# A change to a kernel

A Trainium2 kernel in raw Bass. Each change is traced through the code before it is run; then its result is given, and at the end why.

## The inputs

From the reference program:

~~~python
kernel_name = 'mk_seq_postln_d1_jaxref_r8_4b2c8f'
~~~

The reference program's inputs, by name, type and shape:

~~~text
L0_attn_hidden: float32 [4, 1024, 128]
L0_attn_norm1_w: float32 [128]
L0_attn_norm2_w: float32 [128]
L0_attn_g_wq: float32 [128, 128]
L0_attn_g_kv_down: float32 [128, 32]
L0_attn_g_k_up: float32 [32, 32]
L0_attn_g_v_up: float32 [32, 32]
L0_attn_g_wo: float32 [128, 128]
L0_attn_l_wq: float32 [128, 128]
L0_attn_l_wk: float32 [128, 32]
L0_attn_l_wv: float32 [128, 32]
L0_attn_l_wo: float32 [128, 128]
L0_ffn_sg_w: float32 [256, 128]
L0_ffn_su_w: float32 [256, 128]
L0_ffn_sd_w: float32 [128, 256]
L0_ffn_router_w: float32 [8, 128]
L0_ffn_routing_bias: float32 [8]
L0_ffn_wg: float32 [8, 256, 128]
L0_ffn_wu: float32 [8, 256, 128]
L0_ffn_wd: float32 [8, 128, 256]
~~~

## The kernel

This version passes the check below. Parts that the changes do not touch are left out, as marked.

~~~python
from contextlib import ExitStack
import concourse.bass as bass
from concourse import mybir
F32 = mybir.dt.float32
U32 = mybir.dt.uint32
BF16 = mybir.dt.bfloat16
ALU = mybir.AluOpType
ACT = mybir.ActivationFunctionType
AX = mybir.AxisListType
P = 128
D = 128
HEADS, GROUPS, HD = 16, 4, 8
REP = HEADS // GROUPS
B, S = 4, 1024
TPB = S // P
TILES = B * TPB
WINDOW = 32
CT = 4
CN = CT * P
CHUNKS = TILES // CT
QK = (HEADS + GROUPS) * HD
KV = GROUPS * HD
PROJ = QK + KV
PARTS = 3
# ... lines 25 to 27 left out
EXPERTS, FF = 8, 256
# ... lines 29 to 32 left out
BANK = 512
# ... lines 34 to 36 left out
def pair_count(c, par):
    return (c - par) * 8 + (AHEAD + 1) * 16
def prime(engine, semaphore, per):
    engine.nop().then_inc(semaphore, AHEAD * per)
def nth(steps, name):
    return steps.index(name) + 1
BATCH_CHUNKS = TPB // CT
PREPARE = [(0, "square"), (1, "sum"), (2, "invert"), (3, "refine"), (4, "scale", 0), (6, "scale", 1),
           (5, "turn_tokens", 0), (6, "move_tokens", 0), (7, "turn_tokens", 1), (8, "move_tokens", 1),
           (9, "project", 0, 0), (10, "rotate", 0, 0), (11, "project", 0, 1), (12, "rotate", 0, 1),
           (13, "project", 1, 0), (14, "rotate", 1, 0), (15, "project", 1, 1), (16, "rotate", 1, 1)]
for _c in range(2):
    PREPARE += [(13 + 4 * _c + _n, _stage, _c) for _n, _stage in enumerate(
        ("add", "square_heads", "sum_heads", "invert_heads", "normalise", "part1", "rest", "part23"))]
    PREPARE += [(21 + 4 * _c + 2 * _h + _n, _stage, _c, _h) for _h in range(2)
# ... lines 52 to 59 stand in the diff
def slots_of_run(run):
    slots = []
    if run >= B:
        for qt in range(TPB):
            slots.append([("full", run, qt, qt, g, g * BANK) for g in range(3)])
            last = [("full", run, qt, qt, 3, 0)]
            if qt:
# ... lines 67 to 77 stand in the diff
    x, ident, ident_bf, eps, q_dram, k_dram = (
        st[k] for k in ("x", "ident", "ident_bf", "rms_eps", "q_dram", "k_dram"))
    slots, first_slot = [], []
# ... lines 81 to 87 stand in the diff
    q_of = lambda it: it[1] * TPB + it[2]
    last_of = {}
# ... lines 90 to 95 stand in the diff
    run_weighed = [weighed_upto[first_slot[run + 1] - 1] for run in range(RUNS)]
# ... lines 97 to 103 stand in the diff
        pool_upto.append(sum(len(m) for m in pool_masks.values()))
        dve_upto.append(len(dve_masks))
    turn_step, free_step = [], 0
    for q in range(QTILES):
# ... lines 108 to 125 stand in the diff
        def sb(name, shape, dt=F32):
            return ctx.enter_context(nc.sbuf_tensor(name, shape, dt))
        def ps(name, shape, dt=F32):
            return ctx.enter_context(nc.psum_tensor(name, shape, dt))
        def sem(name):
            return ctx.enter_context(nc.semaphore(name))
        def two(name, shape, dt=F32):
# ... lines 133 to 151 stand in the diff
        squares = sb("squares", [P, 2 * CT * QK])
        sqh = [squares[:, c * CT * QK:(c + 1) * CT * QK] for c in range(2)]
        sq = squares[:, 0:TPB * D].rearrange("p (t d) -> p t d", d=D)
        hs, hi, head_spare = (sb(n, [P, CT * QK // HD]) for n in ("hs", "hi", "head_spare"))
        part = [sb(f"part{i}", [P, CT * QK], BF16) for i in range(PARTS)]
        zq, zk = two("zq", [P, PARTS, CN], BF16), two("zk", [PARTS * KV, CN], BF16)
        masks_made, values, rows_cleared = sem("masks_made"), sem("values"), sem("rows_cleared")
        corners = [sem(f"corners{p}") for p in range(2)]
        stacks = [sem(f"stacks{p}") for p in range(2)]
        stored = [sem(f"stored{p}") for p in range(2)]
        scored, exped, masked, masked_dve, weighed = (
            sem(n) for n in ("scored", "exped", "masked", "masked_dve", "weighed"))
        post, sums_out, sums_turned, heads_turned, y_ready = (
            sem(n) for n in ("post", "sums_out", "sums_turned", "heads_turned", "y_ready"))
# ... lines 166 to 174 stand in the diff
        def post_value(q, name):
            return q * len(POST) + nth(POST, name)
        def chunk_of(unit, c):
            return unit * BATCH_CHUNKS + c
        def rope_value(k, h, name):
            return (2 * k + h) * len(ROPE) + nth(ROPE, name)
        def norm_value(k, name):
            return k * len(NORM) + nth(NORM, name)
        def heads(ap):
            return ap.rearrange("p (n d) -> p n d", d=HD)
        def tiles_of(unit, c=None):
            first = unit % B * TPB
            return slice(first, first + TPB) if c is None else slice(first + c * CT, first + (c + 1) * CT)
        def at_every_step(attend, stages):
            for step in STEPS_ALL:
                attend(step)
                for unit, name, *where in beside.get(step, []):
                    if name in stages:
                        stages[name](unit, *where)
        block = ctx.enter_context(nc.Block())
        @block.sync
# ... lines 196 to 202 stand in the diff
                sp.dma_start(k_dram[unit, :, part_of], zk[c][:]).then_inc(stored[c], 16)
            def load_stacks(run):
                par = run % 2
                for s in stored:
                    sp.wait_ge(s, 32 * (run + 1))
                if run >= 2:
                    sp.wait_ge(weighed, run_weighed[run - 2])
                for i in range(PARTS):
                    for j in range(PARTS):
# ... lines 212 to 214 left out
                        sp.dma_start(ks[par][rows, :, :], k_dram[run, j * KV:(j + 1) * KV].rearrange(
                            "(g d) n -> d g n", d=HD)).then_inc(stacks[par], 16)
            def copy_corners(run):
                sp.wait_ge(values, run + 1)
                for g in range(GROUPS):
                    sp.dma_start(vc[run % 2][g * WINDOW:(g + 1) * WINDOW, :, g, :],
                                 va[run % 2][P - WINDOW:P, :, g, :]).then_inc(corners[run % 2], 16)
            def load_experts():
                for name in ("weights", "w_router", "bias", "rank", "multiples", "numbers"):
                    source = st["expert_ins"][name]
                    sp.dma_start(st[name][:], source if len(source.shape) > 1 else source.partition_broadcast(P)
                                 ).then_inc(st["experts_loaded"], 16)
# ... lines 227 to 240 stand in the diff
        @block.gpsimd
        def _(pool):
            def scale(unit, c):
                k = chunk_of(unit, c)
                pool.wait_ge(summed, SUM * (unit + 1))
                after(pool, xt_turned, k)
                pool.tensor_tensor(xn[:], x[:, tiles_of(unit, c), :],
                                   rstd[:, c * CT:(c + 1) * CT].unsqueeze(2).to_broadcast([P, CT, D]),
                                   ALU.mult).then_inc(xn_ready, 1)
            def add(unit, c):
                k = chunk_of(unit, c)
# ... lines 252 to 259 stand in the diff
                pool.wait_ge(rope, rope_value(chunk_of(run, 1), 1, "values"))
                if run >= 2:
                    pool.wait_ge(weighed, run_weighed[run - 2])
                if run >= B + 2:
                    pool.wait_ge(corners[par], GROUPS * 16 * ((run - B) // 2))
                pool.tensor_copy(va[par][:, :, :, 0:HD],
                                 v_all[:, tiles_of(run), :].rearrange("p t (g d) -> p t g d", d=HD)
                                 ).then_inc(values, 1)
# ... lines 268 to 272 left out
                                   pattern=[[1, P]], channel_multiplier=-1).then_inc(masks_made, 1)
            pool.wait_ge(masks_made, 5)
            pool.affine_select(out=window[:], in_=window[:], compare_op=ALU.is_ge, fill=0.0, base=WINDOW - 1,
                               pattern=[[-1, P]], channel_multiplier=1).then_inc(masks_made, 1)
            for g in range(GROUPS):
                pool.wait_ge(masks_made, 6 + g)
                rows = edge[g * WINDOW:(g + 1) * WINDOW, :]
# ... lines 280 to 286 stand in the diff
                    n = step - 1
                    pool.wait_ge(exped, n + 1)
# ... lines 289 to 300 stand in the diff
                if unit < B:
# ... lines 302 to 308 stand in the diff
                after(act, xn_ready, 2 * unit)
                act.activation(rstd[:], mean[:], ACT.Ln).then_inc(logged, 1)
                act.wait_ge(logged, unit + 1)
                act.activation(rstd[:], rstd[:], ACT.Exp, scale=-0.5).then_inc(inverted, 1)
            def move_tokens(unit, c):
# ... lines 314 to 345 stand in the diff
                        act.wait_ge(weighed, tile_weighed[q])
                        act.wait_ge(sums_turned, q - 1)
                        act.activation(sums[q % 2][:], ps_v[:], ACT.Copy).then_inc(sums_out, 1)
# ... lines 349 to 362 stand in the diff
            def sum_squares(unit):
                dve.wait_ge(squared, unit + 1)
                dve.tensor_reduce(mean[:], sq, AX.X, ALU.add).then_inc(summed, 1)
                dve.wait_ge(summed, SUM * unit + 1)
                dve.tensor_scalar(mean[:], mean[:], 1.0 / D, RMS_EPS, ALU.mult, ALU.add).then_inc(summed, 1)
            def refine(value, of, spare, semaphore, done):
                steps = [(dve.tensor_tensor, spare, value, value, ALU.mult),
# ... lines 370 to 372 left out
                for n, (instruction, *operands) in enumerate(steps):
                    if n:
                        dve.wait_ge(semaphore, done + n)
                    instruction(*operands).then_inc(semaphore, 1)
            def refine_tokens(unit):
                dve.wait_ge(inverted, unit + 1)
                refine(rstd[:], mean[:], spare[:], summed, SUM * unit + 2)
            def rotate(unit, c, h):
                k = chunk_of(unit, c)
                dve.wait_ge(projected, 2 * k + h + 1)
# ... lines 383 to 389 stand in the diff
                cols = slice(2 * h * QK, 2 * (h + 1) * QK)
                cs = cos[:, tile:tile + 2, :].unsqueeze(2).to_broadcast([P, 2, QK // HD, HD])
                dve.tensor_tensor(tcos[:, cols].rearrange("p (t h d) -> p t h d", t=2, d=HD),
                                  pq.rearrange("p t (h d) -> p t h d", d=HD), cs, ALU.mult).then_inc(rope, 1)
                out = tsin[:, cols].rearrange("p (t h i two) -> p t h i two", t=2, i=HD // 2, two=2)
                sn = sin[:, tile:tile + 2, :].rearrange("p t (i two) -> p t i two", two=2)
                for to in range(2):
                    dve.tensor_tensor(out[:, :, :, :, to], half[:, :, :, :, 1 - to],
# ... lines 398 to 404 stand in the diff
                dve.tensor_reduce(hs[:], heads(sqh[c]), AX.X, ALU.add).then_inc(norm, 1)
                dve.wait_ge(norm, norm_value(k, "head_sum"))
                dve.tensor_scalar(hs[:], hs[:], 1.0 / HD, RMS_EPS, ALU.mult, ALU.add).then_inc(norm, 1)
            def normalise(unit, c):
                k = chunk_of(unit, c)
                dve.wait_ge(head_inverted, k + 1)
                refine(hi[:], hs[:], head_spare[:], norm, norm_value(k, "head_mean"))
                dve.wait_ge(norm, norm_value(k, "head_scale"))
# ... lines 413 to 425 stand in the diff
                dve.tensor_copy(sums[q % 2][:], ps_v[:]).then_inc(sums_out, 1)
            def heads_of(q):
                dve.wait_ge(sums_turned, q + 1)
                by_group = ps_m[:].rearrange("p r (g v) -> p r g v", v=VW)
                dve.reciprocal(rden[:], by_group[:, :, :, HD]).then_inc(post, 1)
                dve.wait_ge(post, post_value(q, "denominators"))
                dve.tensor_tensor(on[:].rearrange("p g r d -> p r g d"), by_group[:, :, :, 0:HD],
                                  rden[:].unsqueeze(3).to_broadcast([P, REP, GROUPS, HD]),
                                  ALU.mult).then_inc(post, 1)
            def move_heads(q):
                dve.wait_ge(heads_turned, q + 1)
                dve.tensor_copy(ot[:], ps_m[:, 0, :]).then_inc(post, 1)
            def add_tokens(q):
                dve.wait_ge(y_ready, q + 1)
                at_tile = q % TILES
                tile = x[:, at_tile:at_tile + 1, :]
                dve.tensor_tensor(tile, tile, ps_m[:, 1:2, :], ALU.add).then_inc(post, 1)
            def mask_slot(n):
# ... lines 444 to 450 stand in the diff
            work = {}
            for q in range(QTILES):
                work.setdefault(turn_step[q] + 2, []).append((0, add_tokens, q))
                if q < B * TPB:
                    work.setdefault(last_of[q] + PV_LAG, []).append((2, sums_of, q))
                work.setdefault(turn_step[q], []).append((3, heads_of, q))
                work.setdefault(turn_step[q] + 1, []).append((3, move_heads, q))
            for n in dve_masks:
                work.setdefault(n + 1, []).append((1, mask_slot, n))
            def attend(step):
# ... lines 461 to 520 stand in the diff
                last.then_inc(scored, 1)
            def weigh(m):
                run = slots[m][0][1]
                par = run % 2
                if m == first_slot[run]:
                    pe.wait_ge(values, run + 1)
                    if run >= B:
                        pe.wait_ge(corners[par], GROUPS * 16 * ((run - B) // 2 + 1))
                pe.wait_ge(exped, m + 1)
                if m in pool_masks:
                    pe.wait_ge(masked, pool_upto[m])
                if m in dve_masks:
                    pe.wait_ge(masked_dve, dve_upto[m])
                for it in slots[m]:
                    kind, _, qt, kt, g, at_col = it
                    q = q_of(it)
                    first = kt == qt
                    if first and g == 0:
# ... lines 539 to 556 stand in the diff
            def turn_heads(q):
                pe.wait_ge(post, post_value(q, "heads"))
                pe.transpose(ps_m[:, 0, :], on[:].rearrange("p g r d -> p (g r d)"), ident[:]
                             ).then_inc(heads_turned, 1)
            def project_heads(q):
# ... lines 562 to 567 stand in the diff
                    project_heads(turn_at[step - 2])
                if 0 <= step < N:
                    score(step)
                if 0 <= step - PV_LAG < N:
                    weigh(step - PV_LAG)
                if step in turn_at:
                    turn_sums(turn_at[step])
# ... lines 575 to 579 left out
HT = TILES // HALVES
# ... lines 581 to 587 left out
RING = 4
# ... lines 589 to 594 left out
def at_every_step(engine, work, load=None, take=None):
    step = STEPS[0]
    while step in STEPS:
        if step in LOOPS:
            if load:
                load(step, 0)
            with engine.Fori(0, LOOPS[step]) as i:
                if take:
                    take(step)
                t = engine.snap(i * RING)
                for k in range(RING):
                    work(step + k, t)
                if load:
                    load(step + RING, t)
            step += RING * LOOPS[step]
        else:
            work(step, 0)
            step += 1
def at(table, step, after=0):
    return [c for c, begin in table.items() if begin + after == step]
def expert_phase(nc, ins, out, st):
    x, ident = st["x"], st["ident"]
# ... lines 617 to 625 left out
    with ExitStack() as ctx:
        def sb(name, shape, dt=F32):
            return ctx.enter_context(nc.sbuf_tensor(name, shape, dt))
        def ps(name, shape, dt=F32):
            return ctx.enter_context(nc.psum_tensor(name, shape, dt))
        def sem(name):
            return ctx.enter_context(nc.semaphore(name))
# ... lines 633 to 652 left out
        earlier, ones = sb("earlier", [P, P]), sb("ones", [P, P])
# ... lines 654 to 670 left out
        ps_x = ps("ps_x", [P, CT, D])
        ps_r = ps("ps_r", [P, 4, HT, EXPERTS])
        x_loaded = [sem(f"x_loaded{c}") for c in range(CHUNKS)]
        const, r_dve, r_var, r_squared, r_rstd, r_token, r_turned, r_moved, r_logits = (
            sem(n) for n in ("const", "r_dve", "r_var", "r_squared", "r_rstd", "r_token", "r_turned", "r_moved", "r_logits"))
        p_dve, p_exped, p_ranked, dispatched = (sem(n) for n in ("p_dve", "p_exped", "p_ranked", "dispatched"))
        rows_loaded, y_stored = ([sem(f"{n}{p}") for p in range(RING)] for n in ("rows_loaded", "y_stored"))
        rows_turned, rows_moved = sem("rows_turned"), sem("rows_moved")
        gates, silus, hiddens, h_turned, h_moved, downs, y_out = (
            sem(n) for n in ("gates", "silus", "hiddens", "h_turned", "h_moved", "downs", "y_out"))
        gathered, out_stored = ([sem(f"{n}{p}") for p in range(2)] for n in ("gathered", "out_stored"))
        f_dve, f_squared, f_rstd = sem("f_dve"), sem("f_squared"), sem("f_rstd")
# ... lines 683 to 692 left out
        def _(sp):
# ... lines 694 to 696 left out
            for s in rows_loaded:
                sp.nop().then_inc(s, 16)
            for h in range(HALVES):
                sp.wait_ge(dispatched, (h + 1) * 2 * HT * 16)
                with sp.Fori(0, BLOCKS // 2 // RING) as i:
                    for k in range(RING):
                        m = i * RING + (h * (BLOCKS // 2) + k)
                        sp.wait_ge(rows_turned, count(m - RING, 1, 1 + RING))
                        sp.dma_start(rows[k][:], x_rows[bass.ds(m * (2 * P), 2 * P), :].rearrange(
                            "(t p) d -> p t d", p=P)).then_inc(rows_loaded[k], 16)
            for s in out_stored:
                sp.wait_ge(s, count(CHUNKS // 2, 16, 0))
        @block.gpsimd
        def _(pool):
# ... lines 711 to 721 left out
            def scale(c):
# ... lines 723 to 726 left out
                pool.tensor_tensor(token[:, c * CT:(c + 1) * CT, :], centered[p][:],
                                   rstd[p][:].unsqueeze(2).to_broadcast([P, CT, D]), ALU.mult).then_inc(r_token, 1)
# ... lines 729 to 762 left out
        def _(act):
# ... lines 764 to 779 left out
            def move_hidden(n, i, p):
                act.wait_ge(h_turned, count(n + i, 1, 1))
                act.wait_ge(downs, count(n + i, 1, -1))
                act.activation(hidden_t[p][:], ps_h[:], ACT.Copy).then_inc(h_moved, 1)
# ... lines 784 to 787 left out
            def work(step, i):
# ... lines 789 to 796 left out
                for c in at(BEGIN_AT, step, 1):
                    act.wait_ge(r_dve, count(c, len(R_DVE), nth(R_DVE, "center")))
                    act.wait_ge(r_var, count(c - 2, len(R_VAR), nth(R_VAR, "var")))
                    act.activation(squares[c % 2][:], centered[c % 2][:], ACT.Square).then_inc(r_squared, 1)
                for c in at(BEGIN_AT, step, 2):
                    act.wait_ge(r_turned, c + 1)
                    act.activation(tokens_t[:, c * CN:(c + 1) * CN], ps_x[:], ACT.Copy).then_inc(r_moved, 1)
                for h in at({h: t["logit"] for h, t in PICK_AT.items()}, step):
                    act.wait_ge(p_dve, picked(h, "logit"))
                    act.activation(small["exp"][:], small["logit"][:], ACT.Exp, scale=-1.0).then_inc(p_exped, 1)
                for f in at(END_AT, step, 1):
                    act.wait_ge(f_dve, count(f, len(F_DVE), nth(F_DVE, "center")))
                    act.activation(end_squares[f % 2][:], ending[f % 2][:], ACT.Square).then_inc(f_squared, 1)
# ... lines 810 to 815 left out
        def _(dve):
# ... lines 817 to 838 left out
            class Steps:
                def __init__(self, steps, semaphore, value):
                    self.steps, self.semaphore, self.value = steps, semaphore, value
                def __call__(self, name, instruction, *operands):
                    before = self.value(nth(self.steps, name) - 1)
                    if not isinstance(before, int) or before:
                        dve.wait_ge(self.semaphore, before)
                    instruction(*operands).then_inc(self.semaphore, 1)
# ... lines 847 to 965 left out
        def _(pe):
# ... lines 967 to 986 left out
            def gate_up(n, i, p):
# ... lines 988 to 991 left out
                for t, e in enumerate(weights_of):
                    tile = rows_t[p][:, t * P:(t + 1) * P] if routed(n) else \
                        tokens_t[:, (first_tile(n) + t) * P:(first_tile(n) + t + 1) * P]
                    last = pe.matmul(ps_gu[p][:, t, :], tile, weights[:, bass.ds(e, 2 * FF)],
                                     start=True, stop=True)
                last.then_inc(gates, 1)
            def turn_rows(n, i):
# ... lines 999 to 1001 left out
                for t in range(2):
                    last = pe.transpose(ps_x[:, t, :], rows[m % RING][:, t, :], ident[:])
                last.then_inc(rows_turned, 1)
            def down(n, i, p):
# ... lines 1006 to 1008 left out
                for t, e in enumerate(weights_of):
                    for f in range(2):
                        last = pe.matmul(ps_y[:, t, :], hidden_t[p][:, t, f, :],
                                         weights[:, bass.ds(e + (2 * FF + f * D), D)], start=(f == 0), stop=(f == 1))
                last.then_inc(downs, 1)
            def turn_hidden(n, i, p):
                pe.wait_ge(hiddens, count(n + i, 1, 1))
                pe.wait_ge(h_moved, count(n + i, 1, 0))
                for t in range(2):
                    for f in range(2):
                        last = pe.transpose(ps_h[:, t, f, :], hidden[p][:, t, f * P:(f + 1) * P], ident[:])
                last.then_inc(h_turned, 1)
            def work(step, i):
# ... lines 1022 to 1039 left out
                for c in at(BEGIN_AT, step, 2):
# ... lines 1041 to 1043 left out
                    for t in range(CT):
                        last = pe.transpose(ps_x[:, t, :], token[:, c * CT + t, :], ident[:])
                    last.then_inc(r_turned, 1)
# ... lines 1047 to 1049 left out
                    for t in range(CT):
                        at_tile = c * CT + t
                        last = pe.matmul(ps_r[:, 0, at_tile % HT, :], tokens_t[:, at_tile * P:(at_tile + 1) * P],
                                         w_router[:], start=True, stop=True)
                    last.then_inc(r_logits, 1)
# ... lines 1055 to 1059 left out
def setup_phase(nc, ins, st):
    with ExitStack() as ctx:
# ... lines 1062 to 1064 left out
        loaded, latent_loaded, made, folded = (
            ctx.enter_context(nc.semaphore(n)) for n in ("loaded", "latent_loaded", "made", "folded"))
# ... lines 1067 to 1080 left out
        def _(sp):
            sp.dma_start(down_t[:], ins["g_kv_down_t"]).then_inc(latent_loaded, 16)
# ... lines 1083 to 1121 left out
            dve.tensor_copy(st["wall"][0][:, D:PROJ], ps_w[:]).then_inc(folded, 1)
            dve.wait_ge(folded, 2)
def program(nc, ins, out):
    with ExitStack() as ctx:
        def sb(name, shape, dt=F32):
            return ctx.enter_context(nc.sbuf_tensor(name, shape, dt))
        st = {
            "x": sb("x", [P, TILES, D]),
            "ident": sb("ident", [P, P]), "ident_bf": sb("ident_bf", [P, P], BF16),
            "rms_eps": sb("rms_eps", [P, 1]),
            "wall": [sb(f"wall{n}", [P, PROJ]) for n in range(2)],
            "wo": [sb(f"wo{n}", [P, D]) for n in range(2)],
            "norm_w": [sb(f"norm_w{n}", [P, 1]) for n in range(2)],
# ... lines 1135 to 1146 left out
        with ExitStack() as both:
            st.update(
# ... lines 1149 to 1152 left out
                q_dram=nc.dram_tensor("q_parts", [RUNS, PARTS, HEADS * HD, S], BF16).ap(),
                k_dram=nc.dram_tensor("k_parts", [RUNS, PARTS * KV, S], BF16).ap())
# ... lines 1155 to 1192 left out
~~~

## The check

Each version is built for the chip and then run in the instruction-level simulator with its race detector on. The run must end, and the outputs must be finite and agree with the reference within bounds. A version can fail by a data race, a semaphore race, a deadlock, NaN or inf, wrong values, a read of memory that it has not written, or a refusal by the build. The simulator fills memory that was never written with NaN and refuses most reads of bytes that still belong to an earlier tile. The race detector takes semaphore waits and drains, with what follows from them, as order. Queue order serves between TensorE's matmuls and transposes, except in the row-tile case below; on another engine it does not order a compute instruction's write after an earlier compute instruction's read, whatever the distance. It also counts as data races, when nothing orders them, two engines on one PSUM bank and 32-partition quadrant, reads included; two matmuls from different row tiles of one tiling mode into one bank and quadrant; and two Pool instructions in which different Q7 cores both read or both write the same 16 partitions, the cores being counted from each operand's start partition. A wait on an engine's compute instruction covers its earlier compute instructions. Most reads of SBUF or PSUM bytes last written under another tensor's name are refused, padding included.

## Change 1, to the kernel above

~~~diff
--- before.py
+++ after.py
@@ -52,8 +52,11 @@
                 for _n, _stage in enumerate(("turn_parts", "move_parts"))]
     PREPARE += [(24 + 4 * _c, "store", _c)]
 PREPARE_STEPS = 29
-SLOT_BANKS = (3, 2)
-NPROB = 4
+RING_SLOTS, RING_BANKS = 3, 2
+TILE_SLOTS = (0, 3)
+PROB_SLOTS = 5
+TILE_PROBS = (0, 3, 5, 8)
+PROB_BANKS = PROB_SLOTS * RING_BANKS
 PV_LAG = 3
 LAYERS = 2
 RUNS = LAYERS * B
@@ -67,11 +70,10 @@
                 last.append(("corner", run, qt, qt - 1, None, BANK))
             slots.append(last)
         return slots
-    items = [("full", run, qt, kt, g) for qt in range(TPB) for kt in [qt] + list(range(qt)) for g in range(GROUPS)]
-    while items:
-        banks = SLOT_BANKS[len(slots) % 2]
-        slots.append([item + (k * BANK,) for k, item in enumerate(items[:banks])])
-        items = items[banks:]
+    for qt in range(TPB):
+        for kt in [qt] + list(range(qt)):
+            for first in range(0, GROUPS, RING_BANKS):
+                slots.append([("full", run, qt, kt, first + k, k * BANK) for k in range(RING_BANKS)])
     return slots
 STACK_DMAS = 2 * PARTS * PARTS
 def attention_layers(nc, st):
@@ -81,7 +83,6 @@
     for run in range(RUNS):
         first_slot.append(len(slots))
         slots += slots_of_run(run)
-        assert len(slots) % 2 == 0
     first_slot.append(len(slots))
     N = len(slots)
     QTILES = RUNS * TPB
@@ -90,6 +91,16 @@
     for n, items in enumerate(slots):
         for it in items:
             last_of[q_of(it)] = n
+    L1 = first_slot[B]
+    score_bank = [n % RING_SLOTS * RING_BANKS if n < L1 else TILE_SLOTS[(n - L1) % 2] for n in range(N)]
+    prob_bank = [n % PROB_SLOTS * RING_BANKS if n < L1 else TILE_PROBS[(n - L1) % 4] for n in range(N)]
+    banks_of = [-(-(slots[n][-1][-1] + 1) // BANK) for n in range(N)]
+    def last_before(bank):
+        def overlap(m, n):
+            return bank[m] < bank[n] + banks_of[n] and bank[n] < bank[m] + banks_of[m]
+        return [max((m for m in range(max(n - 2 * PROB_SLOTS, 0), n) if overlap(m, n)), default=None)
+                for n in range(N)]
+    score_before, prob_before = last_before(score_bank), last_before(prob_bank)
     order = [q_of(it) for items in slots for it in items]
     weighed_upto = [sum(len(items) for items in slots[:n + 1]) for n in range(N)]
     tile_weighed = [len(order) - order[::-1].index(q) for q in range(QTILES)]
@@ -97,7 +108,7 @@
     pool_masks, dve_masks, pool_upto, dve_upto = {}, {}, [], []
     for n, items in enumerate(slots):
         diagonal = [it for it in items if it[0] == "full" and it[2] == it[3]]
-        if items[0][1] >= B and n % 2:
+        if n >= L1 and (n - L1) % 2:
             pool_masks[n] = items
         elif diagonal:
             dve_masks[n] = diagonal
@@ -108,18 +119,28 @@
         turn_step.append(max(last_of[q] + PV_LAG + 1, free_step))
         free_step = turn_step[q] + 2
     added_step = [turn_step[(run + 1) * TPB - 1] + 3 for run in range(RUNS)]
-    unit_step = [-PREPARE_STEPS - 1]
+    turning = {turn_step[q] + k for q in range(B * TPB) for k in (-1, 0, 1, 2)}
+    def plan(unit, begin):
+        stages, shift = [], 0
+        for when, *stage in sorted(PREPARE, key=lambda stage: stage[0]):
+            if stage[0] in ("turn_tokens", "project", "turn_parts"):
+                while unit < RUNS - 1 and begin + when + shift in turning:
+                    shift += 1
+            stages.append((begin + when + shift, *stage))
+        return stages
+    plans = [plan(0, -PREPARE_STEPS - 1)]
     for unit in range(1, RUNS):
-        unit_step.append(max(unit_step[-1] + PREPARE_STEPS + 1, added_step[unit - B] + 1 if unit >= B else 0))
+        plans.append(plan(unit, max(plans[-1][-1][0] + 1, added_step[unit - B] + 1 if unit >= B else 0)))
     beside = {}
-    for unit, begin in enumerate(unit_step):
-        for when, *stage in PREPARE:
-            beside.setdefault(begin + when, []).append((unit, *stage))
-    STEPS_ALL = range(unit_step[0], max(turn_step[-1] + 3, max(beside) + 1))
+    for unit, stages in enumerate(plans):
+        for when, *stage in stages:
+            beside.setdefault(when, []).append((unit, *stage))
+    planned = [stages[-1][0] + 1 for stages in plans]
+    STEPS_ALL = range(plans[0][0][0], max(turn_step[-1] + 3, max(beside) + 1))
     POST = ["denominators", "heads", "heads_moved", "added"]
     ROPE = ["cosine", "sine_even", "sine_odd", "values"]
     NORM = ["head_sum", "head_mean", "head_square", "head_product", "head_factor", "head_scale", "normed"]
-    SUM = 6
+    SUM, SPLITS = 6, 3
     def layer(run):
         return run // B
     with ExitStack() as ctx:
@@ -133,19 +154,29 @@
             return [sb(f"{name}{p}", shape, dt) for p in range(2)]
         qs, ks, va, vc = (st[k] for k in ("qs", "ks", "va", "vc"))
         v_all = sb("v_all", [P, TILES, KV])
-        prob = [sb(f"prob{n}", [P, SLOT_BANKS[n % 2] * BANK]) for n in range(NPROB)]
+        prob = sb("prob", [P, PROB_BANKS * BANK])
         sums = two("sums", [P, REP, P])
         rden = sb("rden", [P, REP, GROUPS])
         on = sb("on", [P, GROUPS, REP, HD])
         ot = sb("ot", [P, P])
         band, edge, window = sb("band", [P, P]), sb("edge", [P, WINDOW]), sb("window", [P, P])
-        ps_s = [ps(f"ps_s{n}", [P, SLOT_BANKS[n] * BANK]) for n in range(2)]
+        ps_s = ps("ps_s", [P, RING_SLOTS * RING_BANKS * BANK])
         ps_v = ps("ps_v", [P, REP, P])
         ps_m = ps("ps_m", [P, REP, P])
-        ps_side = ps("ps_side", [P, CN])
-        ps_x = ps_side[:].rearrange("p (t d) -> p t d", d=D)
-        ps_p = ps_side[:].rearrange("p (t d) -> p t d", t=2)
-        ps_z = ps_side[:].bitcast(BF16).rearrange("p (t i n) -> p t i n", t=2, n=P)
+        def scores_at(n, at_col, width):
+            first = score_bank[n] * BANK + at_col
+            return ps_s[:, first:first + width]
+        def probs_at(n, at_col, width):
+            first = prob_bank[n] * BANK + at_col
+            return prob[:, first:first + width]
+        def side(unit):
+            return ps_s[:, 5 * BANK:6 * BANK] if unit == RUNS - 1 else ps_m[:].rearrange("p r n -> p (r n)")
+        def side_tokens(unit):
+            return side(unit).rearrange("p (t d) -> p t d", d=D)
+        def side_projected(unit):
+            return side(unit).rearrange("p (t d) -> p t d", t=2)
+        def side_parts(unit):
+            return side(unit).bitcast(BF16).rearrange("p (t i n) -> p t i n", t=2, n=P)
         mean, rstd, spare = (sb(n, [P, TPB]) for n in ("mean", "rstd", "spare"))
         xn, xt = sb("xn", [P, CT, D]), two("xt", [P, CN])
         tcos, tsin, roped = (sb(n, [P, CT * QK]) for n in ("tcos", "tsin", "roped"))
@@ -166,9 +197,9 @@
         squared, summed, logged, inverted = (sem(n) for n in ("squared", "summed", "logged", "inverted"))
         xn_ready, xt_turned, xt_ready, projected, rope, roped_ready = (
             sem(n) for n in ("xn_ready", "xt_turned", "xt_ready", "projected", "rope", "roped_ready"))
-        head_squared, head_logged, head_inverted, norm, part1_ready, rest_ready, split, turned, parts_out = (
-            sem(n) for n in ("head_squared", "head_logged", "head_inverted", "norm", "part1_ready", "rest_ready", "split",
-                             "turned", "parts_out"))
+        head_squared, head_logged, head_inverted, norm, rest_ready, split, turned, q_parts_out, k_parts_out = (
+            sem(n) for n in ("head_squared", "head_logged", "head_inverted", "norm", "rest_ready", "split",
+                             "turned", "q_parts_out", "k_parts_out"))
         def after(engine, semaphore, value):
             if value > 0:
                 engine.wait_ge(semaphore, value)
@@ -196,7 +227,8 @@
         def _(sp):
             def store(unit, c):
                 k = chunk_of(unit, c)
-                sp.wait_ge(parts_out, 4 * (k + 1))
+                sp.wait_ge(q_parts_out, 2 * (k + 1))
+                sp.wait_ge(k_parts_out, 2 * (k + 1))
                 part_of = slice(c * CN, (c + 1) * CN)
                 sp.dma_start(q_dram[unit, :, :, part_of].rearrange("i r n -> r i n"), zq[c][:]
                              ).then_inc(stored[c], 16)
@@ -227,14 +259,14 @@
                 clear = st["x_rows"].rearrange("(p n) d -> p (n d)", p=P).rearrange("p (a n) -> p a n", n=CN)
                 sp.dma_start(clear, st["zeros"][:].unsqueeze(1).to_broadcast([P, clear.shape[1], CN])
                              ).then_inc(rows_cleared, 16)
-            transfers = [(begin + when, 0, store, (unit, *stage[1:])) for unit, begin in enumerate(unit_step)
-                         for when, *stage in PREPARE if stage[0] == "store"]
+            transfers = [(when, 0, store, (unit, *stage[1:])) for unit, stages in enumerate(plans)
+                         for when, *stage in stages if stage[0] == "store"]
             for run in range(RUNS):
-                free = max(unit_step[run] + PREPARE_STEPS, first_slot[run - 1] + PV_LAG if run >= 2 else 0)
+                free = max(planned[run], first_slot[run - 1] + PV_LAG if run >= 2 else 0)
                 transfers.append((free, 1, load_stacks, (run,)))
                 if run >= B:
                     transfers.append((free, 2, copy_corners, (run,)))
-            transfers.append((unit_step[1] + PREPARE_STEPS, 3, load_experts, ()))
+            transfers.append((planned[1], 3, load_experts, ()))
             for _, _, transfer, where in sorted(transfers, key=lambda t: t[:2]):
                 transfer(*where)
             sp.wait_ge(rows_cleared, 16)
@@ -252,8 +284,13 @@
                 pool.wait_ge(rope, rope_value(k, 1, "sine_odd"))
                 after(pool, norm, norm_value(k - 1, "normed"))
                 pool.tensor_tensor(roped[:], tcos[:], tsin[:], ALU.add).then_inc(roped_ready, 1)
+            def square_heads(unit, c):
+                k = chunk_of(unit, c)
+                pool.wait_ge(roped_ready, k + 1)
+                after(pool, split, SPLITS * (k - 1))
+                pool.tensor_tensor(sqh[c], roped[:], roped[:], ALU.mult).then_inc(head_squared, 1)
             def rest(unit, c):
-                pool.wait_ge(part1_ready, chunk_of(unit, c) + 1)
+                pool.wait_ge(split, SPLITS * chunk_of(unit, c) + 1)
                 pool.tensor_tensor(sqh[c], sqh[c], part[0][:], ALU.subtract).then_inc(rest_ready, 1)
             def copy_values(run):
                 par = run % 2
@@ -280,7 +317,7 @@
                 pool.affine_select(out=rows, in_=rows, compare_op=ALU.is_gt, fill=0.0, base=0,
                                    pattern=[[-1, WINDOW]], channel_multiplier=1).then_inc(masks_made, 1)
             pool.wait_ge(masks_made, 6 + GROUPS)
-            copy_step = {max(unit_step[run] + 17, first_slot[run - 1] + PV_LAG if run >= 2 else 0): run
+            copy_step = {max(planned[run], first_slot[run - 1] + PV_LAG if run >= 2 else 0): run
                          for run in range(RUNS)}
             def attend(step):
                 if step - 1 in pool_masks:
@@ -289,12 +326,12 @@
                     for it in pool_masks[n]:
                         full = it[0] == "full"
                         mask, width = (window, P) if full else (edge, WINDOW)
-                        region = prob[n % NPROB][:, it[5]:it[5] + REP * width].rearrange("p (r q) -> p r q", r=REP)
+                        region = probs_at(n, it[5], REP * width).rearrange("p (r q) -> p r q", r=REP)
                         pool.tensor_tensor(region, region, mask[:].unsqueeze(1).to_broadcast([P, REP, width]),
                                            ALU.mult).then_inc(masked, 1)
                 if step in copy_step:
                     copy_values(copy_step[step])
-            at_every_step(attend, {"scale": scale, "add": add, "rest": rest})
+            at_every_step(attend, {"scale": scale, "add": add, "square_heads": square_heads, "rest": rest})
         @block.scalar
         def _(act):
             def square(unit):
@@ -302,7 +339,7 @@
                     act.wait_ge(st["x_loaded"][unit], 16)
                 else:
                     act.wait_ge(post, post_value((unit - B + 1) * TPB - 1, "added"))
-                after(act, split, 4 * unit)
+                after(act, split, 2 * SPLITS * unit)
                 act.activation(sq, x[:, tiles_of(unit), :], ACT.Square).then_inc(squared, 1)
             def invert(unit):
                 act.wait_ge(summed, SUM * unit + 2)
@@ -314,32 +351,20 @@
                 k = chunk_of(unit, c)
                 act.wait_ge(xt_turned, k + 1)
                 after(act, projected, 2 * (k - 1))
-                act.activation(xt[c][:], ps_side[:], ACT.Copy, scale=st["norm_w"][layer(unit)][:]
+                act.activation(xt[c][:], side(unit), ACT.Copy, scale=st["norm_w"][layer(unit)][:]
                                ).then_inc(xt_ready, 1)
-            def square_heads(unit, c):
-                k = chunk_of(unit, c)
-                act.wait_ge(roped_ready, k + 1)
-                after(act, split, 2 * (k - 1))
-                act.activation(sqh[c], roped[:], ACT.Square).then_inc(head_squared, 1)
             def invert_heads(unit, c):
                 k = chunk_of(unit, c)
                 act.wait_ge(norm, norm_value(k, "head_mean"))
                 act.activation(hi[:], hs[:], ACT.Ln).then_inc(head_logged, 1)
                 act.wait_ge(head_logged, k + 1)
                 act.activation(hi[:], hi[:], ACT.Exp, scale=-0.5).then_inc(head_inverted, 1)
-            def part1(unit, c):
-                k = chunk_of(unit, c)
-                act.wait_ge(norm, norm_value(k, "normed"))
-                after(act, turned, 2 * k)
-                act.activation(part[0][:], sqh[c], ACT.Copy).then_inc(part1_ready, 1)
             def move_parts(unit, c, h):
                 k = chunk_of(unit, c)
                 act.wait_ge(turned, 2 * k + h + 1)
                 after(act, stored[c], 32 * unit)
                 act.activation(zq[c][:].rearrange("p i (t n) -> p t i n", n=P)[:, 2 * h:2 * h + 2],
-                               ps_z[:, :, 0:PARTS, :], ACT.Copy).then_inc(parts_out, 1)
-                act.activation(zk[c][:].rearrange("p (t n) -> p t n", n=P)[:, 2 * h:2 * h + 2],
-                               ps_z[0:PARTS * KV, :, PARTS, :], ACT.Copy).then_inc(parts_out, 1)
+                               side_parts(unit)[:, :, 0:PARTS, :], ACT.Copy).then_inc(q_parts_out, 1)
             def attend(step):
                 for q in range(B * TPB, QTILES):
                     if last_of[q] + PV_LAG + 1 == step:
@@ -349,14 +374,14 @@
                 if not 0 <= step < N:
                     return
                 act.wait_ge(scored, step + 1)
-                if step >= NPROB:
-                    act.wait_ge(weighed, weighed_upto[step - NPROB])
+                if prob_before[step] is not None:
+                    act.wait_ge(weighed, weighed_upto[prob_before[step]])
                 width = sum(REP * (P if it[0] == "full" else WINDOW) for it in slots[step])
-                act.activation(prob[step % NPROB][:, 0:width], ps_s[step % 2][:, 0:width], ACT.Exp,
+                act.activation(probs_at(step, 0, width), scores_at(step, 0, width), ACT.Exp,
                                scale=HD ** -0.5).then_inc(exped, 1)
             nc.scalar.preload_act_table_set("natural_log_exp_and_others")
             at_every_step(attend, {"square": square, "invert": invert, "move_tokens": move_tokens,
-                                   "square_heads": square_heads, "invert_heads": invert_heads, "part1": part1,
+                                   "invert_heads": invert_heads,
                                    "move_parts": move_parts})
         @block.vector
         def _(dve):
@@ -383,7 +408,7 @@
                 after(dve, roped_ready, k)
                 if unit >= B:
                     dve.wait_ge(values, unit - B + 1)
-                pq = ps_p[:, :, 0:QK]
+                pq = side_projected(unit)[:, :, 0:QK]
                 half = pq.rearrange("p t (h i two) -> p t h i two", i=HD // 2, two=2)
                 tile = c * CT + 2 * h
                 cos, sin = st["cos"][layer(unit)], st["sin"][layer(unit)]
@@ -398,7 +423,7 @@
                                       sn[:, :, :, to].unsqueeze(2).to_broadcast([P, 2, QK // HD, HD // 2]),
                                       ALU.mult).then_inc(rope, 1)
                 at_tile = unit % B * TPB + tile
-                dve.tensor_copy(v_all[:, at_tile:at_tile + 2, :], ps_p[:, :, QK:PROJ]).then_inc(rope, 1)
+                dve.tensor_copy(v_all[:, at_tile:at_tile + 2, :], side_projected(unit)[:, :, QK:PROJ]).then_inc(rope, 1)
             def sum_heads(unit, c):
                 k = chunk_of(unit, c)
                 dve.wait_ge(head_squared, k + 1)
@@ -413,13 +438,22 @@
                 dve.tensor_tensor(heads(sqh[c]), heads(roped[:]),
                                   hi[:].unsqueeze(2).to_broadcast([P, CT * QK // HD, HD]),
                                   ALU.mult).then_inc(norm, 1)
+            def part1(unit, c):
+                k = chunk_of(unit, c)
+                dve.wait_ge(norm, norm_value(k, "normed"))
+                after(dve, turned, 2 * k)
+                dve.tensor_copy(part[0][:], sqh[c]).then_inc(split, 1)
             def part23(unit, c):
                 k = chunk_of(unit, c)
                 dve.wait_ge(rest_ready, k + 1)
-                after(dve, turned, 2 * k)
                 dve.tensor_copy(part[1][:], sqh[c]).then_inc(split, 1)
-                dve.wait_ge(split, 2 * k + 1)
+                dve.wait_ge(split, SPLITS * k + 2)
                 dve.tensor_tensor(part[2][:], sqh[c], part[1][:], ALU.subtract).then_inc(split, 1)
+            def move_key_parts(unit, c, h):
+                dve.wait_ge(turned, 2 * chunk_of(unit, c) + h + 1)
+                after(dve, stored[c], 32 * unit)
+                dve.tensor_copy(zk[c][:].rearrange("p (t n) -> p t n", n=P)[:, 2 * h:2 * h + 2],
+                                side_parts(unit)[0:PARTS * KV, :, PARTS, :]).then_inc(k_parts_out, 1)
             def sums_of(q):
                 dve.wait_ge(weighed, tile_weighed[q])
                 after(dve, sums_turned, q - 1)
@@ -444,7 +478,7 @@
                 dve.wait_ge(exped, n + 1)
                 at_col, width = dve_masks[n][0][5], len(dve_masks[n]) * REP
                 mask = window if dve_masks[n][0][1] >= B else band
-                region = prob[n % NPROB][:, at_col:at_col + width * P].rearrange("p (r q) -> p r q", q=P)
+                region = probs_at(n, at_col, width * P).rearrange("p (r q) -> p r q", q=P)
                 dve.tensor_tensor(region, region, mask[:].unsqueeze(1).to_broadcast([P, width, P]),
                                   ALU.mult).then_inc(masked_dve, 1)
             dve.wait_ge(masks_made, 6 + GROUPS)
@@ -461,60 +495,61 @@
                 for _, do, which in sorted(work.get(step, []), key=lambda w: (w[0], w[2])):
                     do(which)
             at_every_step(attend, {"sum": sum_squares, "refine": refine_tokens, "rotate": rotate, "sum_heads": sum_heads,
-                                   "normalise": normalise, "part23": part23})
+                                   "normalise": normalise, "part1": part1, "part23": part23,
+                                   "move_parts": move_key_parts})
         @block.tensor
         def _(pe):
+            readers = [[], [(exped, L1)]]
+            def wait_for_readers(unit):
+                for semaphore, value in readers[unit == RUNS - 1]:
+                    pe.wait_ge(semaphore, value)
             def turn_tokens(unit, c):
                 k = chunk_of(unit, c)
                 pe.wait_ge(xn_ready, k + 1)
-                if c:
-                    pe.wait_ge(xt_ready, k)
-                else:
-                    after(pe, parts_out, 4 * k)
+                wait_for_readers(unit)
                 for t in range(CT):
-                    last = pe.transpose(ps_x[:, t, :], xn[:, t, :], ident[:])
+                    last = pe.transpose(side_tokens(unit)[:, t, :], xn[:, t, :], ident[:])
                 last.then_inc(xt_turned, 1)
+                readers[unit == RUNS - 1] = [(xt_ready, k + 1)]
             def project_tokens(unit, c, h):
                 k = chunk_of(unit, c)
-                pe.wait_ge(xt_ready, unit * BATCH_CHUNKS + 2)
-                if c or h:
-                    pe.wait_ge(rope, rope_value(k, h - 1, "values"))
+                pe.wait_ge(xt_ready, k + 1)
+                wait_for_readers(unit)
                 for t in range(2):
                     at_col = (2 * h + t) * P
-                    last = pe.matmul(ps_p[:, t, 0:PROJ], xt[c][:, at_col:at_col + P], st["wall"][layer(unit)][:],
+                    last = pe.matmul(side_projected(unit)[:, t, 0:PROJ], xt[c][:, at_col:at_col + P], st["wall"][layer(unit)][:],
                                      start=True, stop=True)
                 last.then_inc(projected, 1)
+                readers[unit == RUNS - 1] = [(rope, rope_value(k, h, "values"))]
             def turn_parts(unit, c, h):
                 k = chunk_of(unit, c)
-                pe.wait_ge(split, 2 * (k + 1))
-                if c or h:
-                    pe.wait_ge(parts_out, 2 * (2 * k + h))
-                else:
-                    pe.wait_ge(rope, rope_value(k + 1, 1, "values"))
+                pe.wait_ge(split, SPLITS * (k + 1))
+                wait_for_readers(unit)
                 for t in range(2):
                     at_col = (2 * h + t) * QK
                     for i in range(PARTS):
-                        pe.transpose(ps_z[:, t, i, :], part[i][:, at_col:at_col + HEADS * HD], ident_bf[:])
-                        last = pe.transpose(ps_z[i * KV:(i + 1) * KV, t, PARTS, :],
+                        pe.transpose(side_parts(unit)[:, t, i, :], part[i][:, at_col:at_col + HEADS * HD], ident_bf[:])
+                        last = pe.transpose(side_parts(unit)[i * KV:(i + 1) * KV, t, PARTS, :],
                                             part[i][:, at_col + HEADS * HD:at_col + QK], ident_bf[:])
                 last.then_inc(turned, 1)
+                readers[unit == RUNS - 1] = [(q_parts_out, 2 * k + h + 1), (k_parts_out, 2 * k + h + 1)]
             def score(n):
                 run = slots[n][0][1]
                 par = run % 2
                 if n == first_slot[run]:
                     pe.wait_ge(stacks[par], (run // 2 + 1) * STACK_DMAS * 16)
-                after(pe, exped, n - 1)
+                if score_before[n] is not None:
+                    pe.wait_ge(exped, score_before[n] + 1)
                 for kind, _, qt, kt, g, at_col in slots[n]:
                     if kind == "full":
-                        last = pe.matmul(ps_s[n % 2][:, at_col:at_col + REP * P].rearrange("p (r q) -> p r q", q=P),
+                        last = pe.matmul(scores_at(n, at_col, REP * P).rearrange("p (r q) -> p r q", q=P),
                                          ks[par][:, g, kt * P:(kt + 1) * P],
                                          qs[par][:, g * REP:(g + 1) * REP, qt * P:(qt + 1) * P],
                                          start=True, stop=True)
                         continue
                     for h in range(GROUPS):
-                        last = pe.matmul(ps_s[n % 2][h * WINDOW:(h + 1) * WINDOW,
-                                                     at_col:at_col + REP * WINDOW].rearrange(
-                                                         "p (r q) -> p r q", r=REP),
+                        last = pe.matmul(scores_at(n, at_col, REP * WINDOW)[h * WINDOW:(h + 1) * WINDOW, :].rearrange(
+                                             "p (r q) -> p r q", r=REP),
                                          ks[par][:, h, (kt + 1) * P - WINDOW:(kt + 1) * P],
                                          qs[par][:, h * REP:(h + 1) * REP, qt * P:qt * P + WINDOW],
                                          start=True, stop=True)
@@ -539,18 +574,18 @@
                         after(pe, sums_out, q)
                     if kind == "full":
                         pe.matmul(ps_v[g * VW:(g + 1) * VW, :, :], va[par][:, kt, g, :],
-                                  prob[m % NPROB][:, at_col:at_col + REP * P].rearrange("p (r q) -> p r q", q=P),
+                                  probs_at(m, at_col, REP * P).rearrange("p (r q) -> p r q", q=P),
                                   start=first, stop=(qt == 0 if run >= B else kt == max(qt - 1, 0))
                                   ).then_inc(weighed, 1)
                         continue
                     for h in range(GROUPS):
                         last = pe.matmul(ps_v[h * VW:(h + 1) * VW, :, 0:WINDOW], vc[par][:, kt, h, :],
-                                         prob[m % NPROB][:, at_col:at_col + REP * WINDOW].rearrange(
+                                         probs_at(m, at_col, REP * WINDOW).rearrange(
                                              "p (r q) -> p r q", r=REP), start=False, stop=True)
                     last.then_inc(weighed, 1)
             def turn_sums(q):
                 pe.wait_ge(sums_out, q + 1)
-                after(pe, post, q * len(POST))
+                wait_for_readers(0)
                 for r in range(REP):
                     last = pe.transpose(ps_m[:, r, :], sums[q % 2][:, r, :], ident[:])
                 last.then_inc(sums_turned, 1)
@@ -562,6 +597,7 @@
                 pe.wait_ge(post, post_value(q, "heads_moved"))
                 pe.matmul(ps_m[:, 1, :], ot[:], st["wo"][q // (B * TPB)][:], start=True, stop=True
                           ).then_inc(y_ready, 1)
+                readers[0] = [(post, post_value(q, "added"))]
             turn_at = {step: q for q, step in enumerate(turn_step)}
             def attend(step):
                 if step - 2 in turn_at:
~~~

### Trace

1. Diff inventory, in order.
- Constants: `RING_SLOTS, RING_BANKS = 3, 2`, `TILE_SLOTS`, `PROB_SLOTS = 5`, `TILE_PROBS` replace `SLOT_BANKS` and `NPROB`.
- `slots_of_run`: layer 0 slots always hold two items.
- `score_bank`, `prob_bank`, `banks_of`, `last_before`: new bank maps and reuse distances.
- Mask choice uses `n >= L1`.
- `plan`, `turning`, `plans`, `planned`: stages shift around the head turns. `SPLITS = 3`.
- `prob` becomes one SBUF tensor, `ps_s` one PSUM tensor of 6 banks. `ps_side` goes; `side(unit)` is `ps_m`, or bank 5 of `ps_s` for unit 7.
- Semaphores: `part1_ready` and `parts_out` go; `q_parts_out` and `k_parts_out` come.
- SP: the store waits and the transfer steps.
- Pool: `square_heads` moves here, `rest` waits on `split`, new mask regions and `copy_step`.
- ACT: loses `square_heads`, `part1` and the key half of `move_parts`; `exp` waits on `prob_before`.
- DVE: gains `part1` and `move_key_parts`; `part23` waits on other counts.
- PE: `readers`, `wait_for_readers`, new score and weigh addresses, new `turn_sums` wait.

2. Space. PSUM is 6 banks for `ps_s`, 1 for `ps_v`, 1 for `ps_m`: 8 of 8. `prob` is 10 banks of 2 KiB, and the four old tiles were 3+2+3+2 = 10. Both fit as before.

3. Slot maps. Layer 0 has 36 (qt, kt) pairs a run, two slots each, so 72 a run and L1 = 288. Layer 1 has 16 slots a run. 288 is even, so `(n - L1) % 2` selects the same slots as `n % 2`. `banks_of` gives 1 for at_col 0, 2 for 512, 3 for 1024. TILE_PROBS (0,3,5,8) with 3,2,3,2 banks ends at 10.

4. Does reuse wait long enough, and can it deadlock? In layer 0, `score(n)` waits for exp n-3 and exp n waits for weigh n-5, which PE issues at step n-2. At the border, slot 288 takes prob banks 0-2. Slot 285 holds 0-1 and 286 holds 2-3, so the maximum is 286. PE issues weigh(286) at step 289, after `score(289)`. Score 289 has one bank, bank 3, last held by score slot 286 (286 % 3 = 1, banks 2-3), so it waits only for exp 286. Exp 288 needs weigh 286, and nothing PE does before that needs exp 288. Exp 290 takes banks 5-7 and waits for weigh 287, issued at step 290; score 290 before it needs exp 288 only. Later, exp n waits for weigh n-4. `weighed` and `exped` rise in order, so the newest overlap covers older ones. No cycle here.

5. Can a side stage land inside a head turn on `ps_m`? Turn steps relative to a run are 5, 9, 15, 23, 33, 45, 59, 75. Unit 1 begins at -1: `turn_tokens` at 4 moves to 12, the second one goes to 18, and the unit ends at 43. Unit 2 runs 44 to 85, unit 3 86 to 125, unit 4 126 to 171, unit 5 172 to 211, unit 6 from 223 to 259. The first layer 1 turn is at 293, so `turning` covering only layer 0 is sufficient. Unit 7 begins at 295 in bank 5, which layer 1 slots (banks 0-2 and 3-4) never use, and its first write waits `(exped, L1)`.

6. Is each PE write to the side bank behind the last readers? After `turn_tokens` the list holds `(xt_ready, k + 1)`, after a projection `rope_value(k, h, "values")`, after `turn_parts` both `q_parts_out` and `k_parts_out` at 2k+h+1. `project_heads` leaves `(post, added)`. `turn_sums` waits on whichever came last, and that one stands behind the earlier ones. PE against each reader is ordered. A reading stage sits one step after its writer, and a turn is never nearer than two steps, so this adds no hang.

7. `split` counts. For chunk k: `part1` takes it to 3k+1, then 3k+2, then 3k+3. `rest` waits 3k+1; the last subtract waits 3k+2; `turn_parts` waits 3(k+1). `square` waits 6·unit, which covers two chunks a unit. Pool `square_heads` waits 3(k-1), meaning chunk k-2, the last user of `sqh[c]`, is finished. All these agree. Its operands are SBUF, so Pool may run it.

8. Store: `q_parts_out` and `k_parts_out` each rise once per (c, h), giving 2(k+1) after a chunk. Both waits match. `zq` and `zk` rewrites wait `stored[c]` at 32·unit, one pair of DMAs per unit.

9. Copy steps: 0, 44, 86, 147, 219, 291, 307, 324. They are distinct, so the dict loses no run.

10. The readers of the side bank have been tested against PE; how do they stand against each other? ACT runs `act.wait_ge(turned, 2 * k + h + 1)` and then an `activation` on `side_parts(unit)[:, :, 0:PARTS, :]`. DVE runs `dve.wait_ge(turned, 2 * chunk_of(unit, c) + h + 1)` and then a `tensor_copy` from `side_parts(unit)[0:PARTS * KV, :, PARTS, :]`. Both APs lie in one 2 KiB bank: t=2, i=4, n=128 in bf16 is 2048 bytes. ACT touches partitions 0-127, DVE 0-95, so quadrants 0, 1 and 2 are shared. The columns differ, but bank and quadrant are what count.

11. Does any wait order these two? Take unit 0, c=0, h=0: both need `turned` ≥ 1, and `after(..., stored[c], 0)` emits nothing. ACT increments `q_parts_out`, which DVE never waits on. DVE increments `k_parts_out`, which ACT never waits on. PE and SP wait on both, but only afterwards. The stage lists place both under `"move_parts"` at the same step, and a step is no barrier. In the old code both copies sat on ACT, one after the other. The Trainium skill's PSUM page says that a ScalarE read with a VectorE read on the same bank and quadrant collides, even at disjoint columns, and returns wrong data. The check counts it too.

12. Is it met on every schedule? Both engines are released by the same `turned` increment, and no semaphore path connects them in either direction. It recurs for every (unit, c, h), first in the lead-in at step -8, before any score.

13. Remaining places. `rotate` reads the bank on DVE alone, `move_tokens` on ACT alone. `heads_of`, `move_heads` and `add_tokens` are all DVE. ACT's exp of banks 0-4 never meets bank 5 in layer 1. Only the parts move splits one bank between two engines.

14. Weighing. Bank maps, counts, space and the stage plan hold. The split of `move_parts` between ACT and DVE leaves two unordered reads of one PSUM bank and quadrant, met in unit 0. The forecast is a data race of the PSUM bank kind, ahead of anything numerical.

Verdict before the run: it fails with a data race (chance of passing: 4 in 100).

### Result

The version failed with a data race.

~~~text
PsumBankConflict: PSUM bank conflict (core 0): Activation READ(ps_m) and the earlier DVE READ(ps_m) both use PSUM bank 7, partitions 0-31, and nothing orders them: the earlier instruction is DVE instruction #41 and engine Activation is only synchronized with DVE instructions through #35.
Prior Instruction I-2175 : DVE TensorCopy wait:S[turned]>=1 out=[dt.bfloat16@zk0_set:[[512, 96], [1, 256]]] in=[dt.bfloat16@ps_m_set+384:[[1024, 96], [512, 2], [1, 128]]]  update:S[k_parts_out]++1
Current Instruction I-711 : ACT Activation wait:S[turned]>=1 out=[dt.bfloat16@zq0_set:[[1536, 128], [128, 2], [512, 3], [1, 128]]] in=[dt.bfloat16@ps_m_set:[[1024, 128], [512, 2], [1, 384]], 0, 1, 0] func=ActivationFunctionType.Copy  update:S[q_parts_out]++1
~~~

## Trying a fix

Steps 10 to 12 found this: DVE instruction #41, `I-2175`, and Activation `I-711` both read bank 7, partitions 0-31, after `turned` >= 1. DVE should await `q_parts_out`. Separately, unit 3's `part1` at 115 awaits the turn shifted to 120, past head turn 117.

~~~diff
--- before.py
+++ after.py
@@ -47,5 +47,5 @@
            (13, "project", 1, 0), (14, "rotate", 1, 0), (15, "project", 1, 1), (16, "rotate", 1, 1)]
 for _c in range(2):
-    PREPARE += [(13 + 4 * _c + _n, _stage, _c) for _n, _stage in enumerate(
+    PREPARE += [(13 + 4 * _c + _n + (_stage == "part1"), _stage, _c) for _n, _stage in enumerate(
         ("add", "square_heads", "sum_heads", "invert_heads", "normalise", "part1", "rest", "part23"))]
     PREPARE += [(21 + 4 * _c + 2 * _h + _n, _stage, _c, _h) for _h in range(2)
@@ -452,4 +452,5 @@
             def move_key_parts(unit, c, h):
                 dve.wait_ge(turned, 2 * chunk_of(unit, c) + h + 1)
+                dve.wait_ge(q_parts_out, 2 * chunk_of(unit, c) + h + 1)
                 after(dve, stored[c], 32 * unit)
                 dve.tensor_copy(zk[c][:].rearrange("p (t n) -> p t n", n=P)[:, 2 * h:2 * h + 2],
~~~

ACT's read raises `q_parts_out` to 2k+h+1 before DVE reads; PE awaits both counts, and ACT never awaits `k_parts_out`. The second edit places `part1` of chunk 1 after `turn_parts` (0, 1) is shifted: steps 120, 162 and 206 in units 3, 4 and 5 instead of 115, 157 and 201, each before a head turn. `rest` shares the step but follows on Pool. Left-out waits and a hidden third fault remain the risk. Chance of passing: 82 in 100.

The patched version passed the check.

The run confirms that the patched version has neither a race nor a deadlock; it was not run on a chip. The wait cures the bank conflict: the key copy now follows the query copy, so their overlap is given up, while the split over ACT and DVE stays. The hunk on `part1` also moves chunk 0's by one step in the plan, which nothing needed. No run tested it alone, so the deadlock rests on the printed code. No other place needs mending.

## Why change 1 failed

The deciding rule, stated by the check, is that two engines may not use one PSUM bank and quadrant when nothing orders them, reads included; the Trainium skill's PSUM page says of the chip that two engines collide when they use one bank and quadrant at once, reads included and disjoint columns included. Before the change both activations stood on ACT, so one engine did not compete with another.

The second fault has its own rule: an engine issues its stages in plan order, so a stage that waits for a delayed stage must not stand before work that the delayed stage needs. In the old plan nothing was shifted, and `part1` of chunk 1 stood one step before the `turn_parts` that it waits for.

A chip would be harmed by the first fault too: the page measured ScalarE-read with VectorE-read raising `PSUM_COLLISION`, with wrong data for colliding readers. Both copies here are released by one increment, so overlap is likely (not run).

The trace in hindsight. Steps 10 and 11 decided it, and the message confirms their pair and unit 0. Step 14's "the stage plan hold" is false (from the code; no run showed it); step 6's "this adds no hang" holds only for the side-bank waits that it tests. In unit 3, DVE `part1` of chunk 7 waits `turned` >= 14. At 117 PE's `turn_sums` needs `sums_of`, which DVE issues at 116, behind the blocked `part1`: a deadlock that the earlier race hid. The patched version lacks it, since `part1` of the second chunk now stands at 23 in the plan, sorted after `turn_parts` (0, 1), and takes its shift. Step 5's start of unit 1 is also false: `max(..., 0)` makes it 0, not -1, so its first `turn_tokens` moves from 5, not 4, to 12; its end at 43 stands. The bank maps, turn steps and other unit spans recount correctly. The failing run stopped before the bank maps of layer 1 were used; the patched version keeps them unchanged and passed.

To carry over. When accesses to one PSUM bank and quadrant, reads included, are divided between two engines, look for an order between those two, by a wait or through other engines, and not only between each of them and TensorE. When a planner delays some stages, check that no stage that waits for a delayed one stands, on its own engine, before work that the delayed one needs, directly or through another engine's order.
